# A change to a kernel

A Trainium2 kernel in Tile for eight cores. Each change is traced through the code before it is run; then its result is given, and at the end why.

## The inputs

From the reference program:

~~~python
kernel_name = 'mk_seq_postln_d1_jaxref_r4_e3fa3f'
~~~

The reference program's inputs, by name, type and shape, before any split over the cores:

~~~text
L0_attn_x: bfloat16 [4, 1024, 256]
L0_attn_w_wave: bfloat16 [256, 24]
L0_attn_b_wave: bfloat16 [24]
L0_attn_w_query: bfloat16 [256, 128]
L0_attn_b_query: bfloat16 [128]
L0_attn_key_weight: bfloat16 [16]
L0_attn_w_se1: bfloat16 [256, 64]
L0_attn_b_se1: bfloat16 [64]
L0_attn_w_se2: bfloat16 [64, 256]
L0_attn_b_se2: bfloat16 [256]
L0_attn_w_out: bfloat16 [256, 256]
L0_ffn_ln1_w: bfloat16 [256]
L0_ffn_ln1_b: bfloat16 [256]
L0_ffn_w_qkv: bfloat16 [256, 768]
L0_ffn_w_proj: bfloat16 [256, 256]
L0_ffn_ln2_w: bfloat16 [256]
L0_ffn_ln2_b: bfloat16 [256]
L0_ffn_gate_w: bfloat16 [256, 8]
L0_ffn_gate_b: bfloat16 [8]
L0_ffn_w1: bfloat16 [8, 256, 1024]
L0_ffn_w2: bfloat16 [8, 1024, 256]
~~~

## The kernel

This version passes the check below. Parts that the changes do not touch are left out, as marked.

~~~python
from contextlib import ExitStack
import numpy as np
import ml_dtypes
from concourse import bass, mybir
from concourse.libnrt import (
    PhysicalAddress,
    get_dma_mask_from_physical,
    logical_to_physical_core_id,
)
F32 = mybir.dt.float32
BF = mybir.dt.bfloat16
F16 = mybir.dt.float16
I16 = mybir.dt.int16
I32 = mybir.dt.int32
ALU = mybir.AluOpType
ACTF = mybir.ActivationFunctionType
AX = mybir.AxisListType
ET = mybir.EngineType
ALL = [list(range(8))]
MAGIC = 12582912.0
KBIG = float(2.0**100)
SHIFT = -35.0
NX = 7
NS = (8 + NX) * 64
NCH = (NS + 127) // 128
def input_shard_spec():
    return {"L0_attn_x": (("core_a", "core_b"), None, None)}
def send_to(tc, cc, sem, dst_rank, out_for, src):
    for arm in tc.SwitchCoreId([ET.Pool], n=256):
        me = arm.logical % 8
        to = dst_rank(me)
# ... lines 32 to 34 left out
        pa = PhysicalAddress.from_phys(phys)
# ... lines 36 to 45 left out
        )
def pair_engines():
    n = {
        bin(
            get_dma_mask_from_physical(
                logical_to_physical_core_id(r, 0, trn_type="TRN2"),
                logical_to_physical_core_id(r ^ 1, 0, trn_type="TRN2"),
            )
        ).count("1")
        for r in range(128)
    }
    assert len(n) == 1, n
    return n.pop()
def gather_arms(tc, cc, sem, every, src):
    for arm in tc.SwitchCoreId([ET.Pool], n=256):
        me = arm.logical % 8
        first = logical_to_physical_core_id(arm.logical - me, arm.node_id_4, trn_type="TRN2")
# ... lines 63 to 74 left out
        else:
            n = 0
            for r in range(1, 8):
                phys = logical_to_physical_core_id(arm.logical + r, arm.node_id_4, trn_type="TRN2")
                n += bin(get_dma_mask_from_physical(phys, first)).count("1")
            cc.wait_inc(sem, n, acquire=[every[:]])
def kernel(tc, ins, outs):
    nc = tc.nc
    V, S, P, T, SP = nc.vector, nc.scalar, nc.gpsimd, nc.tensor, nc.sync
    out = outs[0]
    A = {k: v[tuple(slice(None) for _ in v.shape)] for k, v in ins.items()}
# ... lines 86 to 97 left out
    sg = np.arange(-16, 17).astype(np.float32)
    slot_of = lambda p: (p % 64) // 16
    e8 = np.arange(8, dtype=np.float32)
    def rep(a):
        return np.broadcast_to(np.asarray(a, np.float32).reshape(1, -1), (128, np.asarray(a).size))
# ... lines 103 to 124 left out
    NCF = cf_np.shape[2]
# ... lines 126 to 134 left out
        np.concatenate([np.eye(128), np.ones((128, 128)), rep(np.arange(NS))], 1).astype(np.float16), name="chtab"
# ... lines 136 to 139 left out
    with ExitStack() as st:
        cp = st.enter_context(tc.tile_pool(name="const", bufs=1))
        sb = st.enter_context(tc.tile_pool(name="sb", bufs=1))
        wk = st.enter_context(tc.tile_pool(name="wk", bufs=2))
        stq, sta, stb = ExitStack(), ExitStack(), ExitStack()
        pb = stb.enter_context(tc.tile_pool(name="pb", bufs=1, side="right"))
        pq = stq.enter_context(tc.tile_pool(name="pq", bufs=1, side="right"))
        pa = sta.enter_context(tc.tile_pool(name="pa", bufs=1))
        pp = st.enter_context(tc.tile_pool(name="pp", bufs=1, space=bass.MemoryType.PSUM))
        def ps(tag, dt=F32):
            w = (1024 if tag == "big" else 512) * (1 if dt == F32 else 2)
            return pp.tile([128, w], dt, name=tag, tag=tag, bufs=2)
        def ld(shape, dt, src, name, eng=None):
            t = cp.tile(shape, dt, name=name)
            (eng or SP).dma_start(out=t[:], in_=src)
            return t
        xw = pa.tile([128, 7, 256], BF, name="xw")
        def ldx(lb, eng):
            row = half * (128 * (7 - 2 * lb)) + 128 * lb
            eng.dma_start(out=xw[:, lb, :], in_=x[0, bass.ds(row, 128), :])
        dum = cp.tile([128, 1], F32, name="dum")
# ... lines 161 to 163 left out
        wwq = cp.tile([128, 2, 152], BF, name="wwq")
        S.dma_start(out=wwq[:, :, 0:24], in_=A["L0_attn_w_wave"].rearrange("(k p) n -> p k n", p=128))
# ... lines 166 to 168 left out
        bwq = cp.tile([1, 152], BF, name="bwq")
        S.dma_start(out=bwq[:, 0:24], in_=A["L0_attn_b_wave"].unsqueeze(0))
        S.dma_start(out=bwq[:, 24:152], in_=A["L0_attn_b_query"].unsqueeze(0))
        for lb in range(4):
            ldx(lb, SP)
        kwb = cp.tile([128, 16], BF, name="kwb")
        S.dma_start(out=kwb[:], in_=A["L0_attn_key_weight"].unsqueeze(0).partition_broadcast(128))
        cf = cp.tile([128, NCF], F32, name="cf")
        SP.dma_start(out=cf[:], in_=cf_d[bass.ds(half, 1), :, :].rearrange("a p k -> p (a k)"))
        jc = pa.tile([128, 896], F32, name="jc")
        SP.dma_start(out=jc[:], in_=jt_d[bass.ds(half, 1), :].broadcast_to([128, 896]))
# ... lines 180 to 183 left out
        C = lambda n: cf[:, cols[n]]
        tcol, id32, eps = cf[:, 0:4], C("id32"), C("eps")
# ... lines 186 to 190 left out
        vecs = cp.tile([128, 2, 8], BF, name="vecs")
# ... lines 192 to 196 left out
        ones1 = cp.tile([1, 128], BF, name="ones1")
        V.memset(ones1[:], 1.0)
        xaug = pa.tile([128, 7, 8, 33], BF, name="xaug")
        P.memset(xaug[:, :, :, 32:33], 1.0)
        wqk = cp.tile([128, 2, 2, 2, 128], BF, name="wqk")
        for lb in range(7):
            P.tensor_copy(xaug[:, lb, :, 0:32], xw[:, lb, :].rearrange("p (h d) -> p h d", h=8))
        xT = pa.tile([128, 2, 512], BF, name="xT")
        hsb = pa.tile([128, 4, 152], F32, name="hsb")
        for kk in range(4):
            pt = ps("small", BF)
# ... lines 208 to 210 left out
            pj = ps("acc")
            for c in range(2):
                T.matmul(pj[:, 0:152], lhsT=xT[:, c, kk * 128 : kk * 128 + 128], rhs=wwq[:, c, :], start=(c == 0), stop=False)
            T.matmul(pj[:, 0:152], lhsT=ones1[:], rhs=bwq[:], start=False, stop=True)
            S.copy(hsb[:, kk, :], pj[:, 0:152])
        th0 = pa.tile([128, 4, 152], F32, name="th0")
        S.activation(th0[:], hsb[:], ACTF.Tanh, scale=0.5)
        u = pa.tile([128, 4, 152], F32, name="u")
        V.scalar_tensor_tensor(u[:], th0[:], 1.0, hsb[:], ALU.add, ALU.mult)
        tw = pa.tile([128, 4, 24], F32, name="tw")
        S.activation(tw[:], u[:, :, 0:24], ACTF.Tanh, scale=0.25)
        S.activation(tw[:, :, 8:16], u[:, :, 8:16], ACTF.Tanh, scale=0.5)
        uq = pa.tile([128, 32, 16], F32, name="uq")
        V.tensor_tensor(
# ... lines 225 to 229 left out
        qk2 = sb.tile([128, 4, 8], F32, name="qk2")
        V.tensor_reduce(qk2[:].rearrange("p k h -> p (k h)"), uq[:], AX.X, ALU.add)
        r3 = sb.tile([128, 4, 3], F32, name="r3")
        V.tensor_reduce(r3[:].rearrange("p k g -> p (k g)"), tw[:].rearrange("p k (g h) -> p (k g) h", g=3), AX.X, ALU.add)
        sc = sb.tile([128, 12, 4], F32, name="sc")
# ... lines 235 to 245 left out
        def b8(ap):
            return ap.unsqueeze(2).broadcast_to([128, 4, 8])
        b0 = sb.tile([128, 4, 8], F32, name="b0")
        V.tensor_tensor(b0[:], qk2[:], b8(fb), ALU.mult)
        abf = sb.tile([128, 4, 8], F16, name="abf")
        V.scalar_tensor_tensor(abf[:], b0[:], -1e-12, b8(fd), ALU.add, ALU.subtract)
        pos = pa.tile([128, 4, 33], F32, name="pos")
        def b33(ap):
            return ap.unsqueeze(2).broadcast_to([128, 4, 33])
# ... lines 255 to 258 left out
        va = pa.tile([128, 4, 33], F32, name="va")
        vd = pa.tile([128, 4, 33], F32, name="vd")
# ... lines 261 to 263 left out
        nmin = sb.tile([128, 4], F32, name="nmin")
        V.tensor_reduce(nmin[:], va[:], AX.X, ALU.min)
        nneg = sb.tile([128, 4], F32, name="nneg")
        V.tensor_scalar(nneg[:], nmin[:], -1.0, -100.0, ALU.mult, ALU.add)
        tn = sb.tile([128, 4, 8], F32, name="tn")
        V.tensor_tensor(tn[:], abf[:], b8(nneg[:]), ALU.mult)
        mbf = sb.tile([128, 4, 8], F16, name="mbf")
        V.scalar_tensor_tensor(mbf[:], abf[:], -16.0, tn[:], ALU.mult, ALU.min)
        def plain_denominators():
            bb = sb.tile([128, 4, 8], F32, name="bb")
            P.tensor_tensor(bb[:], abf[:], b8(fd), ALU.add)
            zz = pa.tile([128, 32, 33], F32, name="zz")
            zp = sb.tile([128, 4, 8], F32, name="zp")
            V.tensor_tensor(
                zz[:],
                bb[:].rearrange("p k h -> p (k h)").unsqueeze(2).broadcast_to([128, 32, 33]),
                C("asg").unsqueeze(1).broadcast_to([128, 32, 33]),
                ALU.mult,
            )
            V.tensor_tensor(zz[:], zz[:], mbf[:].rearrange("p k h -> p (k h)").unsqueeze(2).broadcast_to([128, 32, 33]), ALU.add)
            zmx = zz
            S.activation(zmx[:], zz[:], ACTF.Exp)
            V.tensor_tensor(
                zz[:].rearrange("p (k h) s -> p k h s", k=4),
                zmx[:].rearrange("p (k h) s -> p k h s", k=4),
                vd[:].unsqueeze(2).broadcast_to([128, 4, 8, 33]),
                ALU.mult,
            )
            V.tensor_reduce(zp[:].rearrange("p k h -> p (k h)"), zz[:], AX.X, ALU.add)
            return zp
        vecf = cp.tile([128, 2, 8], F32, name="vecf")
        P.tensor_copy(vecf[:, :, 0:5], vecs[:, :, 0:5])
        hb2 = cp.tile([128, 2], F32, name="hb2")
        P.tensor_scalar(hb2[:], vecf[:, :, 0], 0.5, 0.0, ALU.mult, ALU.add)
        b1f = cp.tile([64, 2], F32, name="b1f")
        P.tensor_copy(b1f[:, 0:1], bse1[:])
        P.tensor_scalar(b1f[:, 1:2], bse1[:], 0.5, 0.0, ALU.mult, ALU.add)
        gw = cp.tile([128, 2, 8], F32, name="gw")
        gb1 = cp.tile([1, 8], F32, name="gb1")
        on1f = cp.tile([1, 128], F32, name="on1f")
        x1 = sb.tile([128, 4, 256], F32, name="x1")
        xn_own = sb.tile([128, 2, 2, 2, 256], BF, name="xn_own")
        xn_rem = sb.tile([128, 2, 2, 2, 256], BF, name="xn_rem")
        vaug = sb.tile([128, 8, 16, 17], F16, name="vaug")
        qs = pq.tile([128, 2, 2, 8, 256], BF, name="qs")
        ks = pq.tile([128, 4, 8, 256], BF, name="ks")
        P.memset(qs[:].rearrange("p a b c d -> p (a b c d)").bitcast(F32), 0.0)
        for hp in range(2):
# ... lines 312 to 320 left out
        cc1 = pair_cc.enter_context(tc.collective(replica_groups=ALL, shared_outs=[xn_rem[:]], sems=3))
        passed = cc1.remote_sem_update_broadcast(cc1.sems[2]).ins
        SPLIT = [(i, c) for i in range(2) for c in range(2)]
        def proj_qk(src, pr, side, qk, hi_eng):
            pj = ps("small")
            for ck in range(2):
                for n, (i, c) in enumerate(SPLIT):
                    T.matmul(
                        pj[:, ck * 256 : ck * 256 + 256],
                        lhsT=wqk[:, c, qk, ck, :],
                        rhs=src[:, i, c, :],
                        start=(n == 0),
                        stop=(n == 3),
                    )
            hl = wk.tile([128, 2, 512], BF, name="hl", bufs=4)
            (S.copy if hi_eng is S else V.tensor_copy)(hl[:, 0, :], pj[:, 0:512])
            V.tensor_tensor(hl[:, 1, :], pj[:, 0:512], hl[:, 0, :], ALU.subtract)
            for slot, part in enumerate((0, 0, 1) if qk else (0, 1, 0)):
                for hp in range(2):
                    rows = slice(64 * hp + 16 * slot, 64 * hp + 16 * slot + 16)
                    if qk:
                        dst = ks[rows, side * 2 + pr, :, :].rearrange("d (g c) t -> d g (c t)", c=2)
                    else:
                        dst = qs[rows, pr, hp, :, :].rearrange("d (g c) t -> d g (c t)", c=2)
                    SP.dma_start(out=dst, in_=hl[64 * hp : 64 * hp + 64, part, :])
        def proj_v(src, pr, side, hi_eng):
            jbs = slice(side * 4 + 2 * pr, side * 4 + 2 * pr + 2)
            pv = ps("small")
            for j in range(2):
                for n, (i, c) in enumerate(SPLIT):
                    T.matmul(
                        pv[:, j * 256 : j * 256 + 256],
                        lhsT=src[:, i, c, j * 128 : j * 128 + 128],
                        rhs=wqkv[:, c, 512:768],
                        start=(j == 0 and n == 0),
                        stop=(j == 1 and n == 3),
                        skip_group_check=True,
                    )
            pvv = pv[:, 0:512].rearrange("p (j h d) -> p j h d", j=2, h=16)
            (S.copy if hi_eng is S else V.tensor_copy)(vaug[:, jbs, :, 0:16], pvv)
        def prep(kk):
            W = 128 * (4 + kk)
            mid = pa.tile([128, 896], F32, name="mid", bufs=2)
            S.activation(mid[:, :W], jc[:, :W], ACTF.Identity, scale=finv[:, kk : kk + 1], bias=nb[:, kk : kk + 1])
            s0 = pa.tile([128, 896], BF, name="s0", bufs=2)
# ... lines 366 to 368 left out
            n0 = pa.tile([128, 896], BF, name="n0", bufs=1)
            V.tensor_scalar(n0[:, :W].bitcast(I16), s0[:, :W].bitcast(I16), 0x7FFF, None, ALU.bitwise_and)
            V.tensor_scalar(mid[:, :W].bitcast(I32), mid[:, :W].bitcast(I32), 0x7FFFFFFF, None, ALU.bitwise_and)
            miss = pa.tile([128, 896], BF, name="miss", bufs=1)
            V.tensor_scalar(miss[:, :W], mid[:, :W], hf2[:, kk : kk + 1], 15.5 * KBIG, ALU.is_gt, ALU.mult)
            nK = pa.tile([128, 896], BF, name="nK", bufs=2)
            V.tensor_tensor(nK[:, :W], miss[:, :W], n0[:, :W], ALU.add)
            oK = pa.tile([128, 896], BF, name="oK", bufs=2)
            on_k = V.tensor_scalar(oK[:, :W], miss[:, :W], 1.0 / 15.5, 1.0, ALU.mult, ALU.add)
            i2b = i2.unsqueeze(1).broadcast_to([128, 8, 64])
            Da = pa.tile([128, 8, 64], F16, name="Da", bufs=2)
            (V if kk == 0 else P).tensor_tensor(Da[:], i2b, abf[:, kk, :].unsqueeze(2).broadcast_to([128, 8, 64]), ALU.mult)
            Dm = pa.tile([128, 8, 64], F16, name="Dm", bufs=2)
            P.tensor_tensor(Dm[:], i2b, mbf[:, kk, :].unsqueeze(2).broadcast_to([128, 8, 64]), ALU.mult)
            return nK, oK, Da, Dm, on_k.ins
        def attend(kk, nK, oK, Da, Dm, _):
            acc = ps("acc")
            nblk = 4 + kk
            for jb in range(nblk):
                zps = ps("big")
                jsl = slice(jb * 128, jb * 128 + 128)
                for lh, rh, first in ((nK, Da, True), (oK, Dm, False)):
                    for v in range(2):
                        r = slice(64 * v, 64 * v + 64)
                        T.matmul(
                            zps[:, v * 512 : v * 512 + 512],
                            lhsT=lh[r, jsl],
                            rhs=rh[r].rearrange("p h t -> p (h t)"),
                            start=first,
                            stop=not first,
                        )
                E = pa.tile([128, 8, 128], F16, name="E", bufs=3)
                S.activation(
                    E[:].rearrange("p h (v t) -> p v h t", v=2),
                    zps[:].rearrange("p (v h t) -> p v h t", v=2, h=8),
                    ACTF.Exp,
                )
                for h in range(8):
                    T.matmul(
                        acc[:, h * 33 : h * 33 + 33],
                        lhsT=E[:, h, :],
                        rhs=xaug[:, jb, h, :],
                        start=(jb == 0 and h == 0),
                        stop=(jb == nblk - 1 and h == 7),
                        skip_group_check=True,
                    )
            return acc
        def finish(k0, accs, zp):
            nj = len(accs)
            F = 128 * nj
            nm = f"_{nj}"
            den = wk.tile([128, nj, 8], F32, name="den" + nm)
            on = pa.tile([128, nj, 256], F16, name="on" + nm, bufs=2)
# ... lines 422 to 432 left out
            pt = ps("small", F16)
# ... lines 434 to 437 left out
            oT = pa.tile([128, 2, F], F16, name="oT" + nm, bufs=2)
            V.tensor_copy(oT[:], pt[:, 0 : 2 * F].rearrange("p (c t) -> p c t", c=2))
            yield
            p1 = ps("small")
            for c in range(2):
                T.matmul(p1[0:64, 0:F], lhsT=wse1[:, c, :], rhs=oT[:, c, :], start=(c == 0), stop=(c == 1))
            t1 = pa.tile([64, F], F32, name="t1" + nm, bufs=2)
            S.activation(t1[:], p1[0:64, 0:F], ACTF.Tanh, scale=0.5, bias=b1f[:, 1:2])
            h1 = pa.tile([64, F], F32, name="h1" + nm, bufs=2)
            V.tensor_scalar(h1[:], p1[0:64, 0:F], b1f[:, 0:1], None, ALU.add)
            s1 = pa.tile([64, F], F16, name="s1" + nm, bufs=2)
            V.scalar_tensor_tensor(s1[:], t1[:], 1.0, h1[:], ALU.add, ALU.mult)
            yield
            p2 = ps("small")
            for c in range(2):
                T.matmul(p2[:, c * F : c * F + F], lhsT=wse2[:, c * 128 : c * 128 + 128], rhs=s1[:], start=True, stop=True)
            t2 = pa.tile([128, 2, F], F32, name="t2" + nm, bufs=2)
            o2 = pa.tile([128, 2, F], F16, name="o2" + nm, bufs=2)
# ... lines 456 to 459 left out
            p3 = ps("small")
# ... lines 461 to 469 left out
            t3 = pa.tile([128, nj, 256], F32, name="t3" + nm, bufs=2)
            S.activation(t3[:].rearrange("p j n -> p (j n)"), p3[:, 0 : 256 * nj], ACTF.Tanh, scale=0.25)
            g3 = pa.tile([128, nj, 256], F32, name="g3" + nm, bufs=2)
            V.scalar_tensor_tensor(g3[:], t3[:], 1.0, p3[:, 0 : 256 * nj].rearrange("p (j n) -> p j n", j=nj), ALU.add, ALU.mult)
            mv = wk.tile([128, nj, 2], F32, name="mvp" + nm)
            for j in range(nj):
                V.scalar_tensor_tensor(g3[:, j, :], g3[:, j, :], 0.25, xw[:, k0 + j, :], ALU.mult, ALU.add)
                st6 = wk.tile([128, 6], F32, name="st6")
                V.bn_stats(st6[:], g3[:, j, :])
                V.bn_aggr(mv[:, j, :], st6[:])
            rs = wk.tile([128, 4, nj], F32, name="rsp" + nm)
            V.tensor_scalar(rs[:, 0, :], mv[:, :, 1], 1.0 + 1e-5, 1e-10, ALU.mult, ALU.add)
            V.tensor_scalar(rs[:, 1, :], mv[:, :, 1], 1e-5, None, ALU.add)
            P.tensor_tensor(rs[:, 2, :], rs[:, 0, :], eps[:, 0:nj], ALU.pow)
            P.tensor_tensor(rs[:, 3, :], rs[:, 1, :], eps[:, 0:nj], ALU.pow)
            xh = wk.tile([128, nj, 256], F32, name="xhp" + nm)
            for j in range(nj):
                V.tensor_scalar(xh[:, j, :], g3[:, j, :], mv[:, j, 0:1], rs[:, 2, j : j + 1], ALU.subtract, ALU.mult)
            for j in range(nj):
                P.tensor_scalar(x1[:, k0 + j, :], g3[:, j, :], mv[:, j, 0:1], rs[:, 3, j : j + 1], ALU.subtract, ALU.mult)
            yield
            pt2 = ps("small")
# ... lines 492 to 495 left out
            xf = wk.tile([128, 2, F], F32, name="xfp" + nm)
# ... lines 497 to 499 left out
            for c in range(2):
                V.tensor_copy(xn_own[:, pr, 0, c, tl], xf[:, c, :])
                V.tensor_tensor(xn_own[:, pr, 1, c, tl], xf[:, c, :], xn_own[:, pr, 0, c, tl], ALU.subtract)
        def run(g):
            for _ in g:
                pass
        def send_piece(p):
            send_to(tc, cc1, cc1.sems[p], lambda me: me ^ 1, lambda me: xn_rem[:, p].rearrange("p i c t -> p (i c t)"), xn_own[:, p].rearrange("p i c t -> p (i c t)"))
        pr = prep(0)
        acc0 = attend(0, *pr)
        pr = prep(1)
        acc1 = attend(1, *pr)
# ... lines 512 to 514 left out
        pr2 = prep(2)
        pr3 = prep(3)
        for c in range(2):
            for qk in range(2):
                wv = wqkv[:, c, qk * 256 : qk * 256 + 256].rearrange("p (g k h d) -> p k h d g", g=4, k=2, h=2)
                for ck in range(2):
                    for hp in range(2):
                        P.tensor_copy(
                            wqk[:, c, qk, ck, hp * 64 : hp * 64 + 64].rearrange("p (d g) -> p d g", g=4), wv[:, ck, hp, :, :]
                        )
        run(finish(0, (acc0, acc1), zp))
        send_piece(0)
        proj_qk(xn_own[:, 0], 0, 0, 1, S)
        proj_qk(xn_own[:, 0], 0, 0, 0, S)
        proj_v(xn_own[:, 0], 0, 0, S)
        acc2 = attend(2, *pr2)
        run(finish(2, (acc2,), zp))
        P.tensor_copy(gw[:], gwb[:])
        P.tensor_copy(gb1[:], gbb[:])
        P.memset(on1f[:], 1.0)
        ones32 = cp.tile([128, 128], F32, name="ones32")
        P.memset(ones32[:], 1.0)
        gwf = cp.tile([128, 2, 8], F32, name="gwf")
        gwc = cp.tile([128, 2, 8], F32, name="gwc")
        for c in range(2):
            P.tensor_scalar(gwf[:, c, :], gw[:, c, :], vecf[:, c, 3:4], 0.0, ALU.mult, ALU.add)
            P.tensor_scalar(gwc[:, c, :], gw[:, c, :], vecf[:, c, 4:5], 0.0, ALU.mult, ALU.add)
        pc12 = ps("small")
        for c in range(2):
            T.matmul(pc12[:, 0:8], lhsT=ones32[:], rhs=gwf[:, c, :], start=(c == 0), stop=(c == 1))
        for c in range(2):
            T.matmul(pc12[:, 8:16], lhsT=ones32[:], rhs=gwc[:, c, :], start=(c == 0), stop=False)
        T.matmul(pc12[:, 8:16], lhsT=on1f[:], rhs=gb1[:], start=False, stop=True)
        c12 = cp.tile([128, 16], F32, name="c12")
        V.tensor_copy(c12[:], pc12[:, 0:16])
        acc3 = attend(3, *pr3)
        cc1.wait_inc(cc1.sems[0], pair_engines(), acquire=[xn_rem[:, 0]])
        y16 = sb.tile([128, 4, 256], F16, name="y16")
        s12 = sb.tile([128, 4, 256], F32, name="s12")
        xb2 = sb.tile([128, 4, 256], BF, name="xb2")
        lg = sb.tile([128, 4, 8], F32, name="lg")
        oh = sb.tile([128, 4, 8], BF, name="oh")
        def unit(acc, it, piece, hh, j, first, last):
            jb = 2 * piece + j
            pe = pb.tile([128, 8, 128], BF, name="pe", bufs=3)
            def score():
                sps = ps("big")
                for g4 in range(4):
                    T.matmul(
                        sps[:, g4 * 256 : g4 * 256 + 256],
                        lhsT=ks[:, piece, hh * 4 + g4, j * 128 : j * 128 + 128],
                        rhs=qs[:, it // 2, :, hh * 4 + g4, (it % 2) * 128 : (it % 2) * 128 + 128],
                        start=True,
                        stop=True,
                    )
                S.activation(pe[:].rearrange("p h n -> p (h n)"), sps[:], ACTF.Exp, scale=0.25)
            def values():
                for h8 in range(8):
                    h = hh * 8 + h8
                    T.matmul(
                        acc[:, h * 17 : h * 17 + 17],
                        lhsT=pe[:, h8, :],
                        rhs=vaug[:, jb, h, :],
                        start=(first and h8 == 0),
                        stop=(last and h8 == 7),
                        skip_group_check=True,
                    )
            return score, values
        def units_of(acc, it, pieces, first, last):
            l = [(p, hh, j) for p in pieces for hh in range(2) for j in range(2)]
            return [(acc, it, p, hh, j, first and n == 0, last and n == len(l) - 1) for n, (p, hh, j) in enumerate(l)]
        def normalise(acc, it):
            av = acc[:, 0:272].rearrange("p (h d) -> p h d", h=16)
            rd = wk.tile([128, 16], F32, name="rd")
            V.reciprocal(rd[:], av[:, :, 16])
            V.tensor_tensor(
                y16[:, it, :].rearrange("p (h d) -> p h d", h=16),
                av[:, :, 0:16],
                rd[:].unsqueeze(2).broadcast_to([128, 16, 16]),
                ALU.mult,
            )
        def gate(it):
            pt = ps("small", F16)
            for c in range(2):
                T.transpose(pt[:, c * 128 : c * 128 + 128], y16[:, it, c * 128 : c * 128 + 128], id16)
            yT = wk.tile([128, 2, 128], F16, name="yT")
            V.tensor_copy(yT[:], pt[:, 0:256].rearrange("p (c t) -> p c t", c=2))
            yield
            p4 = ps("small")
            for c in range(2):
                T.matmul(p4[:, 0:256], lhsT=yT[:, c, :], rhs=wproj[:, c, :], start=(c == 0), stop=(c == 1))
            x2 = wk.tile([128, 256], F32, name="x2")
            V.tensor_tensor(x2[:], p4[:, 0:256], x1[:, it, :], ALU.add)
            yield
            pt2 = ps("small")
            for c in range(2):
                T.matmul(pt2[:, c * 128 : c * 128 + 128], lhsT=x2[:, c * 128 : c * 128 + 128], rhs=id32, start=True, stop=True)
            st6 = wk.tile([128, 6], F32, name="st6")
            V.bn_stats(st6[:], x2[:])
            mv = wk.tile([128, 2], F32, name="mv")
            V.bn_aggr(mv[:], st6[:])
            rs = wk.tile([128, 4], F32, name="rs")
            V.tensor_scalar(rs[:, 0:1], mv[:, 1:2], 1e-5, None, ALU.add)
            P.tensor_tensor(rs[:, 1:2], rs[:, 0:1], eps[:, 0:1], ALU.pow)
            xf = wk.tile([128, 2, 128], F32, name="xf")
# ... lines 620 to 624 left out
            pl = ps("small")
            for c in range(2):
                T.matmul(pl[:, 0:8], lhsT=xf[:, c, :], rhs=gwf[:, c, :], start=(c == 0), stop=(c == 1))
            lt = wk.tile([128, 8], F32, name="lt")
            V.scalar_tensor_tensor(lt[:], c12[:, 0:8], rs[:, 2:3], pl[:, 0:8], ALU.mult, ALU.add)
            V.scalar_tensor_tensor(lg[:, it, :], lt[:], rs[:, 1:2], c12[:, 8:16], ALU.mult, ALU.add)
            mx = wk.tile([128, 2], F32, name="mx")
            V.tensor_reduce(mx[:, 0:1], lg[:, it, :], AX.X, ALU.max)
            key = wk.tile([128, 8], F32, name="key")
            V.scalar_tensor_tensor(key[:], lg[:, it, :], mx[:, 0:1], C("tie"), ALU.is_equal, ALU.mult)
            V.tensor_reduce(mx[:, 1:2], key[:], AX.X, ALU.max)
            V.tensor_scalar(oh[:, it, :], key[:], mx[:, 1:2], None, ALU.is_equal)
        w12 = []
        def late_loads():
            cc1.wait_inc(cc1.sems[2], passed.remote_sem_inc(), acquire=[xn_rem[:]])
            pair_cc.close()
            sta.close()
            pw = st.enter_context(tc.tile_pool(name="pw", bufs=1))
            w1t = pw.tile([128, 8 * 2 * 1024], BF, name="w1t")
            w2t = pw.tile([128, 8 * 8 * 256], BF, name="w2t")
            w12.extend((w1t, w2t))
            for e in range(8):
                SP.dma_start(
                    out=w1t[:, e * 2048 : (e + 1) * 2048].rearrange("p (k n) -> p k n", k=2),
                    in_=A["L0_ffn_w1"][e].rearrange("(k p) n -> p k n", p=128),
                )
                SP.dma_start(
                    out=w2t[:, e * 2048 : (e + 1) * 2048].rearrange("p (k n) -> p k n", k=8),
                    in_=A["L0_ffn_w2"][e].rearrange("(k p) n -> p k n", p=128),
                )
        def last_k():
            cc1.wait_inc(cc1.sems[1], pair_engines(), acquire=[xn_rem[:, 1]])
            proj_qk(xn_rem[:, 1], 1, 1, 1, V)
        def mark(g, after=None):
            def step():
                if next(g, 0) == 0 and after:
                    after()
            return step
        class Pipe:
            def __init__(self):
                self.behind, self.n = [], 0
            def go(self, units, at):
                for n, u in enumerate(units):
                    score, values = unit(*u)
                    score()
                    self.behind.append(values)
                    if len(self.behind) > 2:
                        self.behind.pop(0)()
                    for f in at.get(n, ()):
                        f()
            def flush(self):
                while self.behind:
                    self.behind.pop(0)()
        with tc.manual_schedule(engines={ET.PE}):
            f3 = finish(3, (acc3,), zp)
            next(f3)
            accs = [None, None]
            proj_qk(xn_rem[:, 0], 0, 1, 1, V)
            f3s = mark(f3, lambda: send_piece(1))
            proj_v(xn_rem[:, 0], 0, 1, V)
            f3s()
            accs = [ps("acc"), ps("acc")]
            pipe = Pipe()
            l = [u for n, p in enumerate((0, 2)) for it in range(2) for u in units_of(accs[it], it, (p,), n == 0, False)]
            pipe.go(
                l,
                {
                    0: [f3s],
                    2: [f3s],
                    5: [f3s],
                    11: [f3s],
                    13: [lambda: proj_qk(xn_own[:, 1], 1, 0, 1, S)],
                    14: [lambda: proj_v(xn_own[:, 1], 1, 0, S)],
                },
            )
            l = [u for n, p in enumerate((1, 3)) for it in range(2) for u in units_of(accs[it], it, (p,), False, n == 1)]
            pipe.go(
                l,
                {
                    1: [last_k],
                    2: [lambda: proj_v(xn_rem[:, 1], 1, 1, V)],
                    4: [lambda: proj_qk(xn_own[:, 1], 1, 0, 0, V)],
                    5: [late_loads],
                },
            )
            steps = []
            for it in range(2, 4):
                acc = ps("acc") if it == 3 else None
# ... lines 713 to 717 left out
                    acc = ps("acc")
# ... lines 719 to 731 left out
        w1t, w2t = w12
        stq.close()
        stb.close()
        pc = st.enter_context(tc.tile_pool(name="pc", bufs=1, side="right"))
        every = pc.tile([128, 7, 1024], BF, name="every")
# ... lines 737 to 740 left out
        rk = ps("small")
        for it in range(4):
# ... lines 743 to 747 left out
        cnt = pc.tile([128, 5, 8], F32, name="cnt")
# ... lines 749 to 753 left out
        for sft, dst in ((1, tmp8), (2, tmpb), (4, incl)):
# ... lines 755 to 759 left out
        be8 = pc.tile([128, NX, 8], F32, name="be8")
        V.tensor_tensor(be8[:], C("blk").rearrange("p (b e) -> p b e", e=8), incl.unsqueeze(1).broadcast_to([128, NX, 8]), ALU.is_ge)
        be = pc.tile([128, NX], F32, name="be")
        V.tensor_reduce(be[:], be8[:], AX.X, ALU.add)
        bei = pc.tile([128, NX], I32, name="bei")
        V.tensor_scalar(bei[:], be[:], 7.0, None, ALU.min)
        rkv = rk[:, 0:32].rearrange("p (k e) -> p k e", k=4)
        slo = pc.tile([128, 4, 8], F32, name="slo")
        sl2 = pc.tile([128, 4, 8], F32, name="sl2")
# ... lines 769 to 772 left out
        slot = pc.tile([128, 4], F32, name="slot")
        V.tensor_reduce(slot[:], slo[:], AX.X, ALU.add)
        pm = pc.tile([128, 4, NS], BF, name="pm")
        for it in range(4):
            V.tensor_scalar(pm[:, it, :], slot_i, slot[:, it : it + 1], None, ALU.is_equal)
        sbp = ps("small")
        for it in range(4):
            ds = pc.tile([128, 128], F16, name="ds", bufs=2)
            V.tensor_scalar(ds[:], id16, slot[:, it : it + 1], None, ALU.mult)
            T.matmul(sbp[:, it * 128 : it * 128 + 128], lhsT=ones16, rhs=ds[:], start=True, stop=True)
        slb = pc.tile([128, 512], F16, name="slb")
        slb_on = V.tensor_copy(slb[:], sbp[:]).ins
        def stage(b):
            ev = V.value_load(bei[0:1, b - 8 : b - 7], min_val=0, max_val=7)
            w1x = pc.tile([128, 2048], BF, name="w1x", bufs=4)
            w2x = pc.tile([128, 2048], BF, name="w2x", bufs=4)
            V.tensor_copy(w1x[:], w1t[:, bass.ds(ev * 2048, 2048)])
            V.tensor_copy(w2x[:], w2t[:, bass.ds(ev * 2048, 2048)])
            return w1x, w2x
        xs = pc.tile([128, 2, NS], BF, name="xs")
# ... lines 793 to 795 left out
                pj = ps("acc")
# ... lines 797 to 803 left out
        moe = ps("big")
        for ch2 in range(NCH):
# ... lines 806 to 810 left out
            yt = ps("acc")
            ytv = yt[:, 0:256].rearrange("p (c t) -> p c t", c=2)
            for bi, b in enumerate(blocks):
# ... lines 814 to 818 left out
                hps = ps("small")
# ... lines 820 to 828 left out
                hT = pc.tile([128, 8, 64], BF, name="hT", bufs=3)
# ... lines 830 to 839 left out
            yb = pc.tile([128, 2, 128], BF, name="yb", bufs=2)
            V.tensor_copy(yb[:, :, 0:nt], ytv[:, :, 0:nt])
            ytp = ps("acc", BF)
            for c in range(2):
                T.transpose(ytp[0:nt, c * 128 : c * 128 + 128], yb[:, c, 0:nt], idb)
            ys = pc.tile([128, 256], BF, name="ys", bufs=2)
            V.tensor_copy(ys[0:nt, :], ytp[0:nt, 0:256])
            ptm = pc.tile([128, 512], BF, name="ptm", bufs=2)
# ... lines 848 to 857 left out
        fin = pc.tile([128, 4, 256], BF, name="fin")
        r4 = pc.tile([128, 4, 256], F32, name="r4")
        mv4 = pc.tile([128, 4, 2], F32, name="mv4")
        for it in range(4):
            V.tensor_tensor(r4[:, it, :], moe[:, it * 256 : it * 256 + 256], s12[:, it, :], ALU.add)
            st6 = wk.tile([128, 6], F32, name="st6")
            V.bn_stats(st6[:], r4[:, it, :])
            V.bn_aggr(mv4[:, it, :], st6[:])
        rs4 = pc.tile([128, 3, 4], F32, name="rs4")
# ... lines 867 to 869 left out
        for it in range(4):
# ... lines 871 to 874 left out
        gather_arms(tc, cc2, cc2.sems[0], every, fin[:].rearrange("p k d -> p (k d)"))
        cc2.wait_inc(cc2.sems[1], passed2.remote_sem_inc(), acquire=[every[:]])
        last_cc.close()
        ev4 = every[:].rearrange("p r (k d) -> p r k d", k=4)
        SP.dma_start(out=out[0, 0:512, :].rearrange("(k p) d -> p k d", p=128), in_=fin[:])
        for b in range(1, 4):
            (S if b % 2 else SP).dma_start(out=out[b, 0:512, :].rearrange("(k p) d -> p k d", p=128), in_=ev4[:, 2 * b - 1, :, :])
        for kk in range(4):
# ... lines 883 to 885 left out
~~~

## The check

Each version is built for the chip and then run in the instruction-level simulator with its race detector on. The run must end, and the outputs must be finite and agree with the reference within bounds. A version can fail by a data race, a semaphore race, a deadlock, NaN or inf, wrong values, a read of memory that it has not written, or a refusal by the build. The simulator fills memory that was never written with NaN and refuses most reads of bytes that still belong to an earlier tile. Tile gives a tile its slot at its first write; tiles of one tag take their slots in the order in which the code first writes them, while other ready work may be reordered; a deadlock over slots is found when the kernel is built. The race detector takes semaphore waits and drains, with what follows from them, as order. Queue order serves between TensorE's matmuls and transposes, except in the row-tile case below; on another engine it does not order a compute instruction's write after an earlier compute instruction's read, whatever the distance. It also counts as data races, when nothing orders them, two engines on one PSUM bank and 32-partition quadrant, reads included; two matmuls from different row tiles of one tiling mode into one bank and quadrant; and two Pool instructions in which different Q7 cores both read or both write the same 16 partitions, the cores being counted from each operand's start partition. A wait on an engine's compute instruction covers its earlier compute instructions. Most reads of SBUF or PSUM bytes last written under another tensor's name are refused, padding included.

## Change 1, to the kernel above

~~~diff
--- before.py
+++ after.py
@@ -95,7 +95,7 @@
             jt[hf, lb * 128 : lb * 128 + 128] = g * 128 + p128 + 0.5
             if lb < 4:
                 tt[hf, :, lb] = g * 128 + p128
-    sg = np.arange(-16, 17).astype(np.float32)
+    sg = np.concatenate([np.arange(17), -np.arange(1, 17)]).astype(np.float32)
     slot_of = lambda p: (p % 64) // 16
     e8 = np.arange(8, dtype=np.float32)
     def rep(a):
@@ -214,9 +214,10 @@
             T.matmul(pj[:, 0:152], lhsT=ones1[:], rhs=bwq[:], start=False, stop=True)
             S.copy(hsb[:, kk, :], pj[:, 0:152])
         th0 = pa.tile([128, 4, 152], F32, name="th0")
-        S.activation(th0[:], hsb[:], ACTF.Tanh, scale=0.5)
         u = pa.tile([128, 4, 152], F32, name="u")
-        V.scalar_tensor_tensor(u[:], th0[:], 1.0, hsb[:], ALU.add, ALU.mult)
+        for cs in (slice(0, 24), slice(24, 152)):
+            S.activation(th0[:, :, cs], hsb[:, :, cs], ACTF.Tanh, scale=0.5)
+            V.scalar_tensor_tensor(u[:, :, cs], th0[:, :, cs], 1.0, hsb[:, :, cs], ALU.add, ALU.mult)
         tw = pa.tile([128, 4, 24], F32, name="tw")
         S.activation(tw[:], u[:, :, 0:24], ACTF.Tanh, scale=0.25)
         S.activation(tw[:, :, 8:16], u[:, :, 8:16], ACTF.Tanh, scale=0.5)
@@ -272,23 +273,26 @@
         def plain_denominators():
             bb = sb.tile([128, 4, 8], F32, name="bb")
             P.tensor_tensor(bb[:], abf[:], b8(fd), ALU.add)
-            zz = pa.tile([128, 32, 33], F32, name="zz")
+            nv = pa.tile([128, 4, 17], F32, name="nv")
+            P.tensor_copy(nv[:, :, 0:1], vd[:, :, 0:1])
+            P.tensor_tensor(nv[:, :, 1:17], vd[:, :, 1:17], vd[:, :, 17:33], ALU.add)
+            zz = pa.tile([128, 32, 17], F32, name="zz")
             zp = sb.tile([128, 4, 8], F32, name="zp")
             V.tensor_tensor(
                 zz[:],
-                bb[:].rearrange("p k h -> p (k h)").unsqueeze(2).broadcast_to([128, 32, 33]),
-                C("asg").unsqueeze(1).broadcast_to([128, 32, 33]),
+                bb[:].rearrange("p k h -> p (k h)").unsqueeze(2).broadcast_to([128, 32, 17]),
+                C("sg")[:, 0:17].unsqueeze(1).broadcast_to([128, 32, 17]),
                 ALU.mult,
             )
-            V.tensor_tensor(zz[:], zz[:], mbf[:].rearrange("p k h -> p (k h)").unsqueeze(2).broadcast_to([128, 32, 33]), ALU.add)
-            zmx = zz
-            S.activation(zmx[:], zz[:], ACTF.Exp)
-            V.tensor_tensor(
-                zz[:].rearrange("p (k h) s -> p k h s", k=4),
-                zmx[:].rearrange("p (k h) s -> p k h s", k=4),
-                vd[:].unsqueeze(2).broadcast_to([128, 4, 8, 33]),
-                ALU.mult,
-            )
+            V.tensor_tensor(zz[:], zz[:], mbf[:].rearrange("p k h -> p (k h)").unsqueeze(2).broadcast_to([128, 32, 17]), ALU.add)
+            S.activation(zz[:], zz[:], ACTF.Exp)
+            for kk in range(4):
+                V.tensor_tensor(
+                    zz[:, kk * 8 : kk * 8 + 8, :],
+                    zz[:, kk * 8 : kk * 8 + 8, :],
+                    nv[:, kk, :].unsqueeze(1).broadcast_to([128, 8, 17]),
+                    ALU.mult,
+                )
             V.tensor_reduce(zp[:].rearrange("p k h -> p (k h)"), zz[:], AX.X, ALU.add)
             return zp
         vecf = cp.tile([128, 2, 8], F32, name="vecf")
@@ -342,7 +346,8 @@
                         dst = ks[rows, side * 2 + pr, :, :].rearrange("d (g c) t -> d g (c t)", c=2)
                     else:
                         dst = qs[rows, pr, hp, :, :].rearrange("d (g c) t -> d g (c t)", c=2)
-                    SP.dma_start(out=dst, in_=hl[64 * hp : 64 * hp + 64, part, :])
+                    last = SP.dma_start(out=dst, in_=hl[64 * hp : 64 * hp + 64, part, :])
+            return last.ins
         def proj_v(src, pr, side, hi_eng):
             jbs = slice(side * 4 + 2 * pr, side * 4 + 2 * pr + 2)
             pv = ps("small")
@@ -381,37 +386,45 @@
             Dm = pa.tile([128, 8, 64], F16, name="Dm", bufs=2)
             P.tensor_tensor(Dm[:], i2b, mbf[:, kk, :].unsqueeze(2).broadcast_to([128, 8, 64]), ALU.mult)
             return nK, oK, Da, Dm, on_k.ins
-        def attend(kk, nK, oK, Da, Dm, _):
+        def attend_units(kk, nK, oK, Da, Dm, _, acc):
+            nblk = 4 + kk
+            def one(jb):
+                E = pa.tile([128, 8, 128], F16, name="E", bufs=4)
+                def score():
+                    zps = ps("big")
+                    jsl = slice(jb * 128, jb * 128 + 128)
+                    for lh, rh, first in ((nK, Da, True), (oK, Dm, False)):
+                        for v in range(2):
+                            r = slice(64 * v, 64 * v + 64)
+                            T.matmul(
+                                zps[:, v * 512 : v * 512 + 512],
+                                lhsT=lh[r, jsl],
+                                rhs=rh[r].rearrange("p h t -> p (h t)"),
+                                start=first,
+                                stop=not first,
+                            )
+                    S.activation(
+                        E[:].rearrange("p h (v t) -> p v h t", v=2),
+                        zps[:].rearrange("p (v h t) -> p v h t", v=2, h=8),
+                        ACTF.Exp,
+                    )
+                def values():
+                    for h in range(8):
+                        T.matmul(
+                            acc[:, h * 33 : h * 33 + 33],
+                            lhsT=E[:, h, :],
+                            rhs=xaug[:, jb, h, :],
+                            start=(jb == 0 and h == 0),
+                            stop=(jb == nblk - 1 and h == 7),
+                            skip_group_check=True,
+                        )
+                return score, values
+            return [one(jb) for jb in range(nblk)]
+        def attend(kk, *pr):
             acc = ps("acc")
-            nblk = 4 + kk
-            for jb in range(nblk):
-                zps = ps("big")
-                jsl = slice(jb * 128, jb * 128 + 128)
-                for lh, rh, first in ((nK, Da, True), (oK, Dm, False)):
-                    for v in range(2):
-                        r = slice(64 * v, 64 * v + 64)
-                        T.matmul(
-                            zps[:, v * 512 : v * 512 + 512],
-                            lhsT=lh[r, jsl],
-                            rhs=rh[r].rearrange("p h t -> p (h t)"),
-                            start=first,
-                            stop=not first,
-                        )
-                E = pa.tile([128, 8, 128], F16, name="E", bufs=3)
-                S.activation(
-                    E[:].rearrange("p h (v t) -> p v h t", v=2),
-                    zps[:].rearrange("p (v h t) -> p v h t", v=2, h=8),
-                    ACTF.Exp,
-                )
-                for h in range(8):
-                    T.matmul(
-                        acc[:, h * 33 : h * 33 + 33],
-                        lhsT=E[:, h, :],
-                        rhs=xaug[:, jb, h, :],
-                        start=(jb == 0 and h == 0),
-                        stop=(jb == nblk - 1 and h == 7),
-                        skip_group_check=True,
-                    )
+            for score, values in attend_units(kk, *pr, acc):
+                score()
+                values()
             return acc
         def finish(k0, accs, zp):
             nj = len(accs)
@@ -480,8 +493,7 @@
             rs = wk.tile([128, 4, nj], F32, name="rsp" + nm)
             V.tensor_scalar(rs[:, 0, :], mv[:, :, 1], 1.0 + 1e-5, 1e-10, ALU.mult, ALU.add)
             V.tensor_scalar(rs[:, 1, :], mv[:, :, 1], 1e-5, None, ALU.add)
-            P.tensor_tensor(rs[:, 2, :], rs[:, 0, :], eps[:, 0:nj], ALU.pow)
-            P.tensor_tensor(rs[:, 3, :], rs[:, 1, :], eps[:, 0:nj], ALU.pow)
+            P.tensor_tensor(rs[:, 2:4, :].rearrange("p a j -> p (a j)"), rs[:, 0:2, :].rearrange("p a j -> p (a j)"), eps[:, 0 : 2 * nj], ALU.pow)
             xh = wk.tile([128, nj, 256], F32, name="xhp" + nm)
             for j in range(nj):
                 V.tensor_scalar(xh[:, j, :], g3[:, j, :], mv[:, j, 0:1], rs[:, 2, j : j + 1], ALU.subtract, ALU.mult)
@@ -522,13 +534,6 @@
                         P.tensor_copy(
                             wqk[:, c, qk, ck, hp * 64 : hp * 64 + 64].rearrange("p (d g) -> p d g", g=4), wv[:, ck, hp, :, :]
                         )
-        run(finish(0, (acc0, acc1), zp))
-        send_piece(0)
-        proj_qk(xn_own[:, 0], 0, 0, 1, S)
-        proj_qk(xn_own[:, 0], 0, 0, 0, S)
-        proj_v(xn_own[:, 0], 0, 0, S)
-        acc2 = attend(2, *pr2)
-        run(finish(2, (acc2,), zp))
         P.tensor_copy(gw[:], gwb[:])
         P.tensor_copy(gb1[:], gbb[:])
         P.memset(on1f[:], 1.0)
@@ -539,16 +544,15 @@
         for c in range(2):
             P.tensor_scalar(gwf[:, c, :], gw[:, c, :], vecf[:, c, 3:4], 0.0, ALU.mult, ALU.add)
             P.tensor_scalar(gwc[:, c, :], gw[:, c, :], vecf[:, c, 4:5], 0.0, ALU.mult, ALU.add)
-        pc12 = ps("small")
-        for c in range(2):
-            T.matmul(pc12[:, 0:8], lhsT=ones32[:], rhs=gwf[:, c, :], start=(c == 0), stop=(c == 1))
-        for c in range(2):
-            T.matmul(pc12[:, 8:16], lhsT=ones32[:], rhs=gwc[:, c, :], start=(c == 0), stop=False)
-        T.matmul(pc12[:, 8:16], lhsT=on1f[:], rhs=gb1[:], start=False, stop=True)
         c12 = cp.tile([128, 16], F32, name="c12")
-        V.tensor_copy(c12[:], pc12[:, 0:16])
-        acc3 = attend(3, *pr3)
-        cc1.wait_inc(cc1.sems[0], pair_engines(), acquire=[xn_rem[:, 0]])
+        def gate_consts():
+            pc12 = ps("small")
+            for c in range(2):
+                T.matmul(pc12[:, 0:8], lhsT=ones32[:], rhs=gwf[:, c, :], start=(c == 0), stop=(c == 1))
+            for c in range(2):
+                T.matmul(pc12[:, 8:16], lhsT=ones32[:], rhs=gwc[:, c, :], start=(c == 0), stop=False)
+            T.matmul(pc12[:, 8:16], lhsT=on1f[:], rhs=gb1[:], start=False, stop=True)
+            V.tensor_copy(c12[:], pc12[:, 0:16])
         y16 = sb.tile([128, 4, 256], F16, name="y16")
         s12 = sb.tile([128, 4, 256], F32, name="s12")
         xb2 = sb.tile([128, 4, 256], BF, name="xb2")
@@ -556,7 +560,7 @@
         oh = sb.tile([128, 4, 8], BF, name="oh")
         def unit(acc, it, piece, hh, j, first, last):
             jb = 2 * piece + j
-            pe = pb.tile([128, 8, 128], BF, name="pe", bufs=3)
+            pe = pb.tile([128, 8, 128], BF, name="pe", bufs=4)
             def score():
                 sps = ps("big")
                 for g4 in range(4):
@@ -582,7 +586,7 @@
             return score, values
         def units_of(acc, it, pieces, first, last):
             l = [(p, hh, j) for p in pieces for hh in range(2) for j in range(2)]
-            return [(acc, it, p, hh, j, first and n == 0, last and n == len(l) - 1) for n, (p, hh, j) in enumerate(l)]
+            return [unit(acc, it, p, hh, j, first and n == 0, last and n == len(l) - 1) for n, (p, hh, j) in enumerate(l)]
         def normalise(acc, it):
             av = acc[:, 0:272].rearrange("p (h d) -> p h d", h=16)
             rd = wk.tile([128, 16], F32, name="rd")
@@ -634,7 +638,7 @@
             V.scalar_tensor_tensor(key[:], lg[:, it, :], mx[:, 0:1], C("tie"), ALU.is_equal, ALU.mult)
             V.tensor_reduce(mx[:, 1:2], key[:], AX.X, ALU.max)
             V.tensor_scalar(oh[:, it, :], key[:], mx[:, 1:2], None, ALU.is_equal)
-        w12 = []
+        w12, last_q = [], []
         def late_loads():
             cc1.wait_inc(cc1.sems[2], passed.remote_sem_inc(), acquire=[xn_rem[:]])
             pair_cc.close()
@@ -643,15 +647,16 @@
             w1t = pw.tile([128, 8 * 2 * 1024], BF, name="w1t")
             w2t = pw.tile([128, 8 * 8 * 256], BF, name="w2t")
             w12.extend((w1t, w2t))
-            for e in range(8):
-                SP.dma_start(
-                    out=w1t[:, e * 2048 : (e + 1) * 2048].rearrange("p (k n) -> p k n", k=2),
-                    in_=A["L0_ffn_w1"][e].rearrange("(k p) n -> p k n", p=128),
-                )
-                SP.dma_start(
-                    out=w2t[:, e * 2048 : (e + 1) * 2048].rearrange("p (k n) -> p k n", k=8),
-                    in_=A["L0_ffn_w2"][e].rearrange("(k p) n -> p k n", p=128),
-                )
+            with tc.issue_after(last_q[0]):
+                for e in range(8):
+                    SP.dma_start(
+                        out=w1t[:, e * 2048 : (e + 1) * 2048].rearrange("p (k n) -> p k n", k=2),
+                        in_=A["L0_ffn_w1"][e].rearrange("(k p) n -> p k n", p=128),
+                    )
+                    SP.dma_start(
+                        out=w2t[:, e * 2048 : (e + 1) * 2048].rearrange("p (k n) -> p k n", k=8),
+                        in_=A["L0_ffn_w2"][e].rearrange("(k p) n -> p k n", p=128),
+                    )
         def last_k():
             cc1.wait_inc(cc1.sems[1], pair_engines(), acquire=[xn_rem[:, 1]])
             proj_qk(xn_rem[:, 1], 1, 1, 1, V)
@@ -665,7 +670,7 @@
                 self.behind, self.n = [], 0
             def go(self, units, at):
                 for n, u in enumerate(units):
-                    score, values = unit(*u)
+                    score, values = u
                     score()
                     self.behind.append(values)
                     if len(self.behind) > 2:
@@ -676,37 +681,51 @@
                 while self.behind:
                     self.behind.pop(0)()
         with tc.manual_schedule(engines={ET.PE}):
+            pipe = Pipe()
+            f01 = finish(0, (acc0, acc1), zp)
+            next(f01)
+            s01 = mark(f01, lambda: send_piece(0))
+            acc2 = ps("acc")
+            pipe.go(attend_units(2, *pr2, acc2), {1: [s01], 2: [s01], 4: [s01]})
+            acc3 = ps("acc")
+            f2 = finish(2, (acc2,), zp)
+            s2 = mark(f2)
+            pipe.go(attend_units(3, *pr3, acc3), {0: [s01], 1: [s2], 3: [s2], 4: [s2], 5: [s01], 6: [s2]})
+            pipe.flush()
             f3 = finish(3, (acc3,), zp)
-            next(f3)
-            accs = [None, None]
+            s3 = mark(f3, lambda: send_piece(1))
+            s3()
+            s2()
+            proj_qk(xn_own[:, 0], 0, 0, 1, S)
+            proj_qk(xn_own[:, 0], 0, 0, 0, S)
+            s3()
+            proj_v(xn_own[:, 0], 0, 0, S)
+            s3()
+            s2()
+            s3()
+            gate_consts()
+            s3()
+            cc1.wait_inc(cc1.sems[0], pair_engines(), acquire=[xn_rem[:, 0]])
             proj_qk(xn_rem[:, 0], 0, 1, 1, V)
-            f3s = mark(f3, lambda: send_piece(1))
             proj_v(xn_rem[:, 0], 0, 1, V)
-            f3s()
+            s2()
+            s3()
+            s3()
             accs = [ps("acc"), ps("acc")]
-            pipe = Pipe()
             l = [u for n, p in enumerate((0, 2)) for it in range(2) for u in units_of(accs[it], it, (p,), n == 0, False)]
             pipe.go(
                 l,
                 {
-                    0: [f3s],
-                    2: [f3s],
-                    5: [f3s],
-                    11: [f3s],
-                    13: [lambda: proj_qk(xn_own[:, 1], 1, 0, 1, S)],
-                    14: [lambda: proj_v(xn_own[:, 1], 1, 0, S)],
+                    1: [lambda: proj_qk(xn_own[:, 1], 1, 0, 1, S)],
+                    2: [lambda: proj_v(xn_own[:, 1], 1, 0, S)],
+                    8: [last_k],
+                    9: [lambda: proj_v(xn_rem[:, 1], 1, 1, V)],
+                    11: [lambda: last_q.append(proj_qk(xn_own[:, 1], 1, 0, 0, V))],
+                    12: [late_loads],
                 },
             )
             l = [u for n, p in enumerate((1, 3)) for it in range(2) for u in units_of(accs[it], it, (p,), False, n == 1)]
-            pipe.go(
-                l,
-                {
-                    1: [last_k],
-                    2: [lambda: proj_v(xn_rem[:, 1], 1, 1, V)],
-                    4: [lambda: proj_qk(xn_own[:, 1], 1, 0, 0, V)],
-                    5: [late_loads],
-                },
-            )
+            pipe.go(l, {})
             steps = []
             for it in range(2, 4):
                 acc = ps("acc") if it == 3 else None
~~~

### Trace

1. The hunks in order.
 - `sg` becomes 0..16 then -1..-16, still 33 values.
 - `th0`/`u` are computed in column slices 0:24 and 24:152.
 - `plain_denominators` folds 33 offsets to 17: new `nv` [128,4,17] in pool `pa`, `zz` shrinks, and `C("sg")[:, 0:17]` replaces `C("asg")`.
 - `proj_qk` returns the last SP DMA's instruction.
 - `attend` splits into `attend_units` with `score`/`values`; tag `E` goes to 4 buffers.
 - `finish` merges two `pow` ops into one over `rs[:, 2:4, :]`, with `eps[:, 0 : 2 * nj]`.
 - The straight-line finish/send/attend block is removed; `pc12` moves to `gate_consts`.
 - `pe` goes to 4 buffers; `units_of` now returns built units; `Pipe.go` unpacks pairs.
 - `late_loads` wraps its DMAs in `tc.issue_after(last_q[0])`.
 - The manual PE schedule is rewritten, with `s01`, `s2`, `s3` stepping three generators, and the sends and `wait_inc` on `cc1.sems[0]` and `[1]` moved.

2. Sign fold. Are the 17 terms the same sum? `C("sg")[:, 0:17]` is 0..16, which is |s|. The copy of `vd[:, :, 0:1]` covers s=0, and `vd[:, :, 1:17] + vd[:, :, 17:33]` pairs +1 with -1 up to +16 with -16. The exponent depends only on |s|, so the sum is equal provided `vd` is per offset; the lines that make `vd` and the `cols` table are left out. The min over `va` does not depend on order. `nv` is fully written (1 + 16 = 17) before V reads it, with all operands in SBUF, which is legal for Pool.

3. Slices of `u`: 0:24 and 24:152 cover 152 columns. `tw` reads 0:24 and `uq` follows later in code, so every read has a tracked writer.

4. The merged `pow`. `rs` is [128,4,nj], so rows 2:4 merge into 2·nj contiguous elements. With nj=2, `eps` needs 4 columns; its width is left out. Rows 0 and 1 are written by V just before. Nothing printed contradicts it.

5. PSUM slots. `big` takes 2 banks × 2, `acc` 1 × 2, `small` 1 × 2: 8 banks, unchanged. `acc2` is first written after `next(f01)`; are acc0 and acc1 free by then? `finish` reads `accs` in the part before `pt` and the first `yield` (partly left out), so their readers precede. `acc3` takes acc1's slot likewise. The later `accs` pair needs acc2 and acc3 read, which s2 at index 1 and the first `s3()` do. No cycle on PE appears.

6. Does `s2` read acc2 before its last block is summed? attend 2 has 6 units. After its `go`, two `values` (units 4 and 5) are behind. In the next `go`, n=0 appends a third and pops unit 4; n=1 pops unit 5, then runs `s2`. The sum is complete. `finish(3)` follows `pipe.flush()`, so acc3 is complete too.

7. `E` and `pe` with 4 buffers: at score n, values n-1 and n-2 are pending, so three are live. Tiles are made early in a list, but the first write is in `score`, in order. This closes.

8. `last_q[0]` is appended at index 11 of the 16-unit `go`, and `late_loads` runs at 12. `xn_rem` is last read by `proj_v` at index 9 and by `last_k` at 8, ahead of the close. Units for p=2 begin at index 8; `proj_qk(xn_rem[:, 0])` and `proj_v` precede the `go`. p=1 and p=3 units run in the second `go`, after indices 1, 2, 8 and 9. Producers are in code order.

9. How many steps does each generator take? The step is `if next(g, 0) == 0 and after: after()`. A yield gives None, exhaustion gives 0, and calling an exhausted generator again gives 0 again. In the old code f3 gets `next(f3)`, one `f3s()`, and `f3s` at 0, 2, 5 and 11: six calls. `proj_qk(xn_own[:, 1], ...)` at 13 needs the last segment finished, and `sems[1]` needs the send, so exhaustion comes by call 6. Were it earlier, the old code would already send twice. The diff adds no `yield` to `finish`, whose printed yields number three with others possibly in the left-out lines.

10. The new f01 calls: `next(f01)`, s01 at 1, 2, 4 of the first `go`, then at 0 and 5 of the second. That is six, so piece 0 is sent once, which agrees with six segments.

11. The new f3 calls: after `s3 = mark(...)` (1); after the two own `proj_qk` (2); after `proj_v(xn_own[:, 0]...)` (3); after the second loose `s2()` (4); after `gate_consts()` (5); then `s3()` and `s3()` at the end (6, 7). Call 6 exhausts and runs `send_piece(1)`. Call 7 finds the generator exhausted, gets 0, and runs `send_piece(1)` again. For f2: four in the `go` plus three loose, seven, but its mark has no `after`, so the extra call does nothing.

12. What does the second send touch? `send_to(tc, cc1, cc1.sems[1], me ^ 1, xn_rem[:, 1], xn_own[:, 1])`: the same semaphore and the same peer bytes. The receiver waits once, `cc1.wait_inc(cc1.sems[1], pair_engines(), acquire=[xn_rem[:, 1]])`. With n = pair_engines(), 2n increments arrive and the wait asks for n. The Trainium skill's DMA page states that each participating engine increments as its own share lands, and that two DMAs in flight on one semaphore can fill a count between them before either has wholly landed. So the wait can be met by a mix of both sends.

13. Does anything order the second send behind the receiver's wait? Both calls stand side by side, with no wait from the peer between them; the body of `send_to` is partly left out. The second remote write may also land while `last_k` and `proj_v` read `xn_rem[:, 1]`, a data race as well, though with equal bytes. The remaining n increments have no wait before `pair_cc.close()`.

14. Weighing: the arithmetic, slots and pipeline order close, with `eps` width and `vd` resting on left-out lines. The double `send_piece(1)` follows from counting calls and occurs on every core. Its first mark should be on `cc1.sems[1]`, where one wait faces two sets of increments; the overlapping write to `xn_rem` ranks second. The forecast is a semaphore race.

Verdict before the run: it fails with a semaphore race (chance of passing: 10 in 100).

### Result

The version failed with a data race.

~~~text
concourse.bass_interp.WorkerRaceCondition: Worker process crashed during simulation: 6 (exit code 1), 7 (exit code 1)
Worker 6 raised bass_rust.RaceCondition: Multi-core race on xn_rem_279: prior op issued by core 4, current op issued by core 4 (detected on core 5)
WRITE(xn_rem_279) without proper synchronization with prior op WRITE(xn_rem_279) that updates collective_1_88 to 16, but this WRITE only waited on collective_1_88 >= 0.
Prior Instruction I-1283 :  PL RemoteDMAHostgenTriggerAnt wait:S[monotonic_255]>=R[Pool_monotonic_255_cnt] out=[dt.bfloat16@xn_rem_279_set+1024:[[2048, 128], [1, 1024]]] in=[dt.bfloat16@xn_own_278_set+1024:[[2048, 128], [1, 1024]]] local_sem_update=SyncUpdate(sync_type='semaphore', id=121, ant_name='DMAHOSTGEN3_88', update_mode='sem-add-imm', update_value=16, update_reg=None) dma_engine_masks=[65535] alu_ops=[0] n_srcs=[1] n_dsts=[1] dst_core_ids=[3] dst_routing_ids=[0] dst_write_sems=[102] dst_write_sem_names=['collective_1_88'] src_core_ids=[256] src_read_sems=[256] src_read_sem_names=['']   [cut]
Current Instruction I-1540 :  PL RemoteDMAHostgenTriggerAnt wait:S[monotonic_255]>=R[Pool_monotonic_255_cnt] out=[dt.bfloat16@xn_rem_279_set+1024:[[2048, 128], [1, 1024]]] in=[dt.bfloat16@xn_own_278_set+1024:[[2048, 128], [1, 1024]]] local_sem_update=SyncUpdate(sync_type='semaphore', id=106, ant_name='DMAHOSTGEN0_88', update_mode='sem-add-imm', update_value=16, update_reg=None) dma_engine_masks=[65535] alu_ops=[0] n_srcs=[1] n_dsts=[1] dst_core_ids=[3] dst_routing_ids=[0] dst_write_sems=[102] dst_write_sem_names=['collective_1_88'] src_core_ids=[256] src_read_sems=[256] src_read_sem_names=[''] [cut]
Prior Instruction Traceback:
File "kernel.py", line 712, in kernel
s3()
File "kernel.py", line 666, in step
after()
File "kernel.py", line 696, in <lambda>
s3 = mark(f3, lambda: send_piece(1))
File "kernel.py", line 519, in send_piece
se
~~~

## Trying a fix

Step 11 found it. Prior I-1283, from `s3()` at line 712, raises collective_1_88 to 16; current I-1540 rewrites `xn_rem` after waiting only for 0. Its traceback is cut. The repair needs exactly six `s3` calls; the seventh `s2` is the same slip, harmless.

~~~diff
--- before.py
+++ after.py
@@ -709,6 +709,4 @@
             proj_qk(xn_rem[:, 0], 0, 1, 1, V)
             proj_v(xn_rem[:, 0], 0, 1, V)
-            s2()
-            s3()
             s3()
             accs = [ps("acc"), ps("acc")]
~~~

Six calls of `s3` remain, and the sixth both exhausts `f3` and sends piece 1, as line 712 shows. `f2` runs the same body with one accumulator, so its sixth call also ends it and the removed one emitted nothing. No tile, slot or byte is added. The remaining risk is a second fault after the send, in `last_k`, `late_loads` or the numbers, which the stopped run had not shown; the closed parts of the trace make that less likely. Chance of passing: 86 in 100.

The patched version passed the check.

The pass confirms that six `s3()` calls send piece 1 once, and that `f2` needs no seventh call, which the try inferred across left-out lines; the patched version was not run on a chip. For the check the patch cures the fault and gives up nothing of the change. "The repair needs exactly six `s3` calls" is too narrow: `mark` could instead skip `after()` once the generator is exhausted.

## Why change 1 failed

The rule, from the message: a remote write over bytes that another instruction's earlier remote write fills must be ordered after it. Identical bytes do not lift it.

Before the change the same `mark` was in use, with nothing in it against a repeat. What kept it from sending twice was the count alone: `next(f3)` and five `f3s` calls, so that the last one ended the generator and sent.

Nothing printed rewrites `xn_own[:, 1]` between the two sends, so the reported pair leaves the same bytes whichever write lands last.

On a chip. The overlap of the two equal writes does no harm to the result by itself, but by the DMA page the one wait on `cc1.sems[1]` can be met by a mix of both sends before the first has wholly landed, so harm on a chip is not ruled out (not run).

The trace in hindsight. Step 11's count holds. Step 14 chose the wrong consequence: it put the two sets of increments on `cc1.sems[1]` first and "the overlapping write to `xn_rem` ranks second", without asking which is met earlier.

Step 13 noticed that no wait from the peer stands between the two calls, but set the second write only against the receiver's reads in `last_k` and `proj_v`. The nearer conflict is write against write. It arises at the second send, whereas the `wait_inc` on `cc1.sems[1]` is declared only later, in `last_k` at index 8.

The second set of increments of step 12 is gone from the patched version, since only one send remains. Step 11's remark that the extra `s2()` does nothing holds, because `mark(f2)` has no `after`; the patched version passes without that call.

To carry over. When a schedule steps a generator through a wrapper with a completion action, count the calls against the segments, or let the wrapper skip the action once the generator is exhausted. If it is a remote send, compare the two writes with each other before looking at the receiver's wait.
